# A change to a kernel

A Trainium2 kernel in Tile for eight cores. Each change is traced through the code before it is run; then its result is given, and at the end why.

## The inputs

From the reference program:

~~~python
kernel_name = 'mk_macaron_d1_jaxref_r8_c31123'
_drawn_inputs = setup_float32
def setup_float32(seed: int=0):
    np.random.seed(seed)
    _w = jnp.asarray
    def _L0_attn_setup():
        import jax, jax.numpy as jnp
        import numpy as np
        HIDDEN = 128
        HEADS = 16
        HEAD_DIM = HIDDEN // HEADS
        key = jax.random.key(0)
        ks = jax.random.split(key, 9)
        s = 1.0 / np.sqrt(HIDDEN)
        def lin(kw, kb):
            W = jax.random.uniform(kw, (HIDDEN, HIDDEN), jnp.float32, -s, s)
            b = jax.random.uniform(kb, (HIDDEN,), jnp.float32, -s, s)
            return (W, b)
        Wq, bq = lin(ks[0], ks[1])
        Wk, bk = lin(ks[2], ks[3])
        Wv, bv = lin(ks[4], ks[5])
        Wo, bo = lin(ks[6], ks[7])
        x = jax.random.normal(ks[8], (2, 256, HIDDEN), jnp.float32)
        return {'x': x, 'Wq': Wq, 'bq': bq, 'Wk': Wk, 'bk': bk, 'Wv': Wv, 'bv': bv, 'Wo': Wo, 'bo': bo}
    _L0_attn_in = _L0_attn_setup()
    def _L0_ffn_setup():
        import jax, jax.numpy as jnp
        import numpy as np
        K = 2
        key = jax.random.key(0)
        ks = jax.random.split(key, 7)
        B, S, D, E = (2, 256, 128, 8)
        H = 4 * D
        sd = 1.0 / np.sqrt(D)
        sh = 1.0 / np.sqrt(H)
        return {'x': jax.random.normal(ks[0], (B, S, D), jnp.float32), 'Wr': jax.random.normal(ks[1], (D, E), jnp.float32) * sd, 'br': jax.random.normal(ks[2], (E,), jnp.float32) * sd, 'W1': jax.random.normal(ks[3], (E, D, H), jnp.float32) * sd, 'b1': jax.random.normal(ks[4], (E, H), jnp.float32) * sd, 'W2': jax.random.normal(ks[5], (E, H, D), jnp.float32) * sh, 'b2': jax.random.normal(ks[6], (E, D), jnp.float32) * sh}
    _L0_ffn_in = _L0_ffn_setup()
    _d = {'L0_attn_x': _L0_attn_in['x'], 'L0_attn_Wq': _L0_attn_in['Wq'], 'L0_attn_bq': _L0_attn_in['bq'], 'L0_attn_Wk': _L0_attn_in['Wk'], 'L0_attn_bk': _L0_attn_in['bk'], 'L0_attn_Wv': _L0_attn_in['Wv'], 'L0_attn_bv': _L0_attn_in['bv'], 'L0_attn_Wo': _L0_attn_in['Wo'], 'L0_attn_bo': _L0_attn_in['bo'], 'L0_ffn_Wr': _L0_ffn_in['Wr'], 'L0_ffn_br': _L0_ffn_in['br'], 'L0_ffn_W1': _L0_ffn_in['W1'], 'L0_ffn_b1': _L0_ffn_in['b1'], 'L0_ffn_W2': _L0_ffn_in['W2'], 'L0_ffn_b2': _L0_ffn_in['b2']}
    _x0 = _d['L0_attn_x']
    _d['L0_attn_x'] = jax.random.normal(jax.random.fold_in(jax.random.key(0), 1), (8, 512, 128), dtype=_x0.dtype)
    del _x0
    return _d
def setup_float32(seed=0):
    import zlib
    import numpy as np
    out = dict(_drawn_inputs(seed))
    spreads = {}
    factors = {'L0_attn_Wq': 2.751, 'L0_attn_bq': 8.0, 'L0_attn_Wk': 2.67, 'L0_attn_bk': 8.0}
    for name, (base, spread) in spreads.items():
        noise = np.random.default_rng([zlib.crc32(name.encode()), seed]).standard_normal(out[name].shape)
        drawn = base * np.exp(spread * noise) if base else spread * noise
        out[name] = jnp.asarray(drawn.astype(out[name].dtype))
    for name, factor in factors.items():
        out[name] = (out[name] * factor).astype(out[name].dtype)
    return out
def setup_inputs():
    return {k: jnp.asarray(v).astype(jnp.bfloat16) for k, v in setup_float32(0).items()}
~~~

## The kernel

This version passes the check below.

~~~python
import contextlib
import numpy as np
from concourse import mybir, bass
F32 = mybir.dt.float32
BF = mybir.dt.bfloat16
I32 = mybir.dt.int32
ACTF = mybir.ActivationFunctionType
OP = mybir.AluOpType
AX = mybir.AxisListType
ET = mybir.EngineType
P = 128
E = 8
S = 512
SCALE = float(1.0 / np.sqrt(8))
BOUND = 60.0
def input_shard_spec():
    return {"L0_attn_x": (("core_a", "core_b", "hbm"), None, None)}
def run(first, *others):
    while True:
        for _ in range(first[1]):
            try:
                next(first[0])
            except StopIteration:
                return
        for gen, n in others:
            for _ in range(n):
                next(gen, None)
def kernel(tc, ins, outs):
    nc = tc.nc
    out = outs[0]
    g = lambda n: ins["L0_" + n]
    with (
        tc.sbuf_pool(name="const", bufs=1) as cp,
        tc.sbuf_pool(name="big", bufs=1) as bp,
        tc.sbuf_pool(name="work", bufs=2) as wp,
        contextlib.ExitStack() as stack,
    ):
        stack.enter_context(tc.block(schedule_with_timeline_sim=True))
        nc.scalar.preload_act_table_set("natural_log_exp_and_others")
        BANKS = {"up": 3, "S": 3, "ph": 2, "ch": 1, "acc": 1, "po": 1, "acc3": 1, "acc4": 1, "up4": 2}
        phases = []
        def ps(tag, shape, dt=F32, name=None):
            pool = phases[-1]["outer" if "outer" in phases[-1] and tag in ("ph", "ch", "acc") else "pool"]
            return pool.tile(list(shape), dt, name=name or tag, tag=tag, bufs=BANKS[tag])
        xs = bp.tile([P, 4, P], BF, name="xs")
        nc.sync.dma_start(out=xs[:], in_=g("attn_x")[0].rearrange("(p c) d -> p c d", c=4))
        ident = cp.tile([P, P], BF, name="ident")
        identf = cp.tile([P, P], F32, name="identf")
        warm = cp.tile([P, 512], BF, name="warm")
        b2p = cp.tile([P, P], BF, name="b2p")
        brow = cp.tile([P, P], BF, name="brow")
        onesb = cp.tile([P, P], BF, name="onesb")
        eps = cp.tile([P, 1], F32, name="eps")
        nc.vector.memset(ident[:], 1.0)
        nc.vector.memset(warm[:], 0.0)
        nc.vector.memset(eps[:], 1e-5)
        nc.vector.memset(b2p[:], 0.0)
        nc.vector.memset(brow[:], 0.0)
        nc.vector.memset(onesb[:], 1.0)
        wr = cp.tile([P, E], BF, name="wr")
        brb = cp.tile([P, E], BF, name="brb")
        w1 = bp.tile([P, E, 512], BF, name="w1")
        w2 = bp.tile([P, E, 4, P], BF, name="w2")
        w1v = g("ffn_W1").rearrange("e d h -> d e h")
        w2v = g("ffn_W2").rearrange("e (p c) d -> p e c d", c=4)
        w1b = bp.tile([P, E, 512], BF, name="w1b")
        nc.scalar.dma_start(out=w1b[0:1], in_=warm[0:1].unsqueeze(1).to_broadcast([1, E, 512]))
        nc.scalar.dma_start(out=w1[0:1], in_=g("ffn_b1")[:, :].rearrange("(o e) h -> o e h", o=1))
        nc.scalar.dma_start(out=wr[:], in_=g("ffn_Wr")[:, :])
        nc.scalar.dma_start(out=brb[:], in_=g("ffn_br")[:].partition_broadcast(P))
        nc.scalar.dma_start(out=b2p[0:8], in_=g("ffn_b2")[:, :])
        for i in range(4):
            es = slice(2 * i, 2 * i + 2)
            nc.sync.dma_start(out=w1[1:P, es], in_=w1v[1:P, es])
            nc.sync.dma_start(out=w1b[1:P, es], in_=w1v[0:1, es].to_broadcast([P - 1, 2, 512]))
            nc.sync.dma_start(out=w2[:, es], in_=w2v[:, es])
        wqkvo = bp.tile([P, 4, P], BF, name="wqkvo")
        bvb = cp.tile([P, P], BF, name="bvb")
        bob = cp.tile([P, P], BF, name="bob")
        for i, n in enumerate(["Wq", "Wk", "Wv", "Wo"]):
            nc.sync.dma_start(out=wqkvo[:, i], in_=g("attn_" + n)[:, :])
        nc.sync.dma_start(out=brow[0:1], in_=g("attn_bq")[:].rearrange("(o p) -> o p", o=1))
        nc.sync.dma_start(out=brow[1:2], in_=g("attn_bk")[:].rearrange("(o p) -> o p", o=1))
        nc.sync.dma_start(out=bvb[:], in_=g("attn_bv")[:].partition_broadcast(P))
        nc.sync.dma_start(out=bob[:], in_=g("attn_bo")[:].partition_broadcast(P))
        sel = cp.tile([P, E, P], BF, name="sel")
        vaug = bp.tile([P, 4, 16, 9], BF, name="vaug")
        oslow = bp.tile([P, 4, P], BF, name="oslow")
        x1 = bp.tile([P, 4, P], F32, name="x1")
        x1b = bp.tile([P, 4, P], F32, name="x1b")
        x2 = bp.tile([P, 4, P], F32, name="x2")
        kT = bp.tile([P, S], BF, name="kT")
        qc = bp.tile([P, S], BF, name="qc")
        qm = bp.tile([P, 16, S], BF, name="qm")
        fin = bp.tile([P, 4, P], BF, name="fin")
        wrc = cp.tile([P, E], F32, name="wrc")
        bT = cp.tile([P, 2], F32, name="bT")
        wT = bp.tile([P, 4, P], BF, name="wT")
        w1c = bp.tile([P, E, 512], BF, name="w1c")
        mx = cp.tile([P, 4], F32, name="mx")
        flag = cp.tile([P, 1], I32, name="flag")
        is0 = cp.tile([P, 1], F32, name="is0")
        not0 = cp.tile([P, 1], F32, name="not0")
        nc.vector.memset(is0[:], 0.0)
        nc.vector.memset(is0[0:1], 1.0)
        nc.vector.memset(not0[:], 1.0)
        nc.vector.memset(not0[0:1], 0.0)
        def prep_w1(e, eng):
            eng.tensor_tensor(w1c[:, e], w1[:, e], w1b[:, e], OP.subtract)
        def ln_stats(src, n):
            st = wp.tile([P, n, 6], F32, name=f"st{n}")
            mv = wp.tile([P, n, 2], F32, name=f"mv{n}")
            for c in range(n):
                nc.vector.bn_stats(st[:, c], src[:, c])
            for c in range(n):
                nc.vector.bn_aggr(mv[:, c], st[:, c])
            lv = wp.tile([P, n], F32, name=f"lv{n}")
            nc.scalar.activation(lv[:], mv[:, :, 1], ACTF.Ln, bias=eps[:])
            rs = wp.tile([P, n], F32, name=f"rs{n}")
            nc.scalar.activation(rs[:], lv[:], ACTF.Exp, scale=-0.5)
            return rs, mv
        def normalized(src, n, rs, mv):
            xn = wp.tile([P, n, P], BF, name=f"xn{n}")
            for c in range(n):
                nc.vector.tensor_scalar(xn[:, c], src[:, c], mv[:, c, 0:1], rs[:, c:c + 1], OP.subtract, OP.mult)
            return xn
        def transposed(xn, n, pivot, name):
            pt = ps("ch", (P, n * P), BF, "pt")
            for c in range(n):
                nc.tensor.transpose(pt[:, c * P:(c + 1) * P], xn[:, c], ident[:])
            xT = wp.tile([P, n * P], BF, name=name + str(n))
            if pivot:
                nc.vector.tensor_scalar(xT[:], pt[:], not0[:], is0[:], OP.mult, OP.add)
            else:
                nc.vector.tensor_copy(xT[:], pt[:])
            return xT
        def router_in(src, n, f32):
            pt = ps("ch", (P, n * P), F32 if f32 else BF, "ptr")
            for c in range(n):
                nc.tensor.transpose(pt[:, c * P:(c + 1) * P], src[:, c], (identf if f32 else ident)[:])
            xT = wp.tile([P, n * P], F32, name=f"xT{n}{f32}")
            if f32:
                nc.vector.tensor_copy(xT[:], pt[:])
            else:
                nc.scalar.copy(xT[:], pt[:])
            return xT
        def router(xT, n, rs, res):
            pr = ps("ch", (P, n, E), F32, "pr")
            for c in range(n):
                nc.tensor.matmul(pr[:, c], xT[:, c * P:(c + 1) * P], wrc[:], start=True, stop=True)
            bc = [P, n, E]
            sc = wp.tile(bc, F32, name=f"sc{n}")
            m8 = wp.tile([P, n, 8], F32, name=f"m8{n}")
            ex = wp.tile(bc, F32, name=f"ex{n}")
            sm = wp.tile([P, n], F32, name=f"sm{n}")
            for c in range(n):
                nc.vector.scalar_tensor_tensor(sc[:, c], pr[:, c], rs[:, c:c + 1], brb[:], OP.mult, OP.add)
            for c in range(n):
                nc.vector.max(m8[:, c], sc[:, c])
            nc.vector.tensor_tensor(ex[:], sc[:], m8[:, :, 0:1].to_broadcast(bc), OP.subtract)
            nc.scalar.activation(ex[:], ex[:], ACTF.Exp)
            for c in range(n):
                nc.vector.scalar_tensor_tensor(ex[:, c], sc[:, c], m8[:, c, 1:2], ex[:, c], OP.is_ge, OP.mult)
            nc.vector.tensor_reduce(out=sm[:], in_=ex[:], axis=AX.X, op=OP.add)
            nc.vector.reciprocal(sm[:], sm[:])
            w = wp.tile(bc, F32, name=f"w{n}", bufs=3)
            nc.vector.scalar_tensor_tensor(w[:], ex[:], 0.5, sm[:].unsqueeze(2).to_broadcast(bc), OP.mult, OP.mult)
            res["w"] = w
            yield
        def ffn(res, n, src, dst, act, phtag="ph", accs=("acc",), off=0):
            N = n * P
            kk = 512 // N
            w1v4 = w1c[:].rearrange("p e (i k) -> p e i k", k=4)
            hts, box = {}, {"u": 0, "y": 0}
            sums = [wp.tile([P, n, P], F32, name=f"sums{n}{i}") for i in range(3 - n)]
            def up(e):
                hts[e] = hT = wp.tile([P, 4, N], BF, name=f"hT{n}", bufs=4)
                for k0 in range(0, 4, kk):
                    ph = ps(phtag, (P, kk, N), F32, "ph")
                    for k in range(kk):
                        nc.tensor.matmul(ph[:, k], w1v4[:, e, :, k0 + k], res["xo"][:, off * P:off * P + N], start=True, stop=True)
                    d = hT[:, k0:k0 + kk]
                    if box["u"] in act if isinstance(act, set) else box["u"] * act[0] % act[1] < act[0]:
                        nc.scalar.activation(d, ph[:], ACTF.Relu)
                    else:
                        nc.vector.tensor_scalar(d, ph[:], 0.0, None, OP.max)
                    box["u"] += 1
                    yield
            def down(e):
                if e % 2 == 0:
                    y = box["yt"] = ps(accs[box["y"] % len(accs)], (P, 2, n, P), F32, "y")
                    box["y"] += 1
                y = box["yt"]
                for k in range(4):
                    for c in range(n):
                        nc.tensor.matmul(y[:, e % 2, c], hts[e][:, k, c * P:(c + 1) * P], w2[:, e, k],
                                         start=(e % 2 == 0 and k == 0 and c == 0), stop=False, skip_group_check=True)
                nc.tensor.matmul(y[:, e % 2], sel[:, e], b2p[:].unsqueeze(1).to_broadcast([P, n, P]),
                                 start=False, stop=True, skip_group_check=True)
            def combine(e0):
                m, last = len(sums), e0 + 2 == E
                for e in (e0, e0 + 1):
                    for c in range(n):
                        acc = sums[0 if last else e % m][:, c]
                        y, w = box["yt"][:, e % 2, c], res["w"][:, off + c, e:e + 1]
                        if m == 2 and e == 1:
                            nc.vector.tensor_scalar(acc, y, w, None, OP.mult)
                        else:
                            nc.vector.scalar_tensor_tensor(dst[:, c] if e == E - 1 else acc, y, w,
                                                           acc if e else src[:, c], OP.mult, OP.add)
                if m == 2 and e0 + 4 == E:
                    nc.vector.tensor_tensor(sums[0][:], sums[0][:], sums[1][:], OP.add)
            for e in range(E):
                yield from up(e)
                if e:
                    down(e - 1)
                    yield
                if e and e % 2 == 0:
                    while "w" not in res:
                        yield
                    combine(e - 2)
                    yield
            down(E - 1)
            combine(E - 2)
            yield
        def weights(res):
            wgp = wp.tile([P, 2, P], BF, name="wgp")
            nc.gpsimd.memset(wgp[:], 0.0)
            while "w" not in res:
                yield
            nc.vector.tensor_copy(wgp[:, :, 0:E], res["w"][:])
            pw = ps("ch", (P, 256), BF, "pw")
            for c in range(2):
                nc.tensor.transpose(pw[:, c * P:(c + 1) * P], wgp[:, c], ident[:])
            res["wgT"] = wgT = wp.tile([P, 256], BF, name="wgT")
            nc.vector.tensor_copy(wgT[:], pw[:])
            yield
            res["wb"] = wb = wp.tile([P, E, 256], BF, name="wb")
            for e in range(0, E, 2):
                pb = ps("up", (P, 2, 256), F32, "pb")
                for i in range(2):
                    nc.tensor.matmul(pb[:, i], sel[:, e + i], wgT[:], start=True, stop=True)
                nc.vector.tensor_tensor(wb[:, e:e + 2, 0:P], pb[:, :, 0:P], res["xo"][:, 0:P].unsqueeze(1).to_broadcast([P, 2, P]),
                                        OP.mult)
                nc.scalar.copy(wb[:, e:e + 2, P:256], pb[:, :, P:256])
                yield
        def ffn_weighted(res, off, src, dst, act):
            ts = slice(off * P, (off + 1) * P)
            w1v4 = w1c[:].rearrange("p e (i k) -> p e i k", k=4)
            order, hts = range(E), {}
            acc = ps("acc", (P, P), F32, "acc")
            nc.tensor.matmul(acc[:], res["wgT"][:, ts], b2p[:], start=True, stop=False, skip_group_check=True)
            def down(e):
                for k in range(4):
                    nc.tensor.matmul(acc[:], hts[e][:, k], w2[:, e, k], start=False, stop=(k == 3 and e == order[-1]),
                                     skip_group_check=True)
            for i, e in enumerate(order):
                wt = res["wb"][:, e, ts]
                hts[e] = hT = wp.tile([P, 4, P], BF, name="hT1", bufs=4)
                ph = ps("ph", (P, 4, P), F32, "ph")
                for k in range(4):
                    nc.tensor.matmul(ph[:, k], w1v4[:, e, :, k], wt if act else res["xo"][:, ts], start=True, stop=True)
                if act:
                    nc.scalar.activation(hT[:], ph[:], ACTF.Relu)
                else:
                    nc.vector.scalar_tensor_tensor(hT[:], ph[:], 0.0, wt.unsqueeze(1).to_broadcast([P, 4, P]), OP.max, OP.mult)
                yield
                if i:
                    down(order[i - 1])
                    yield
            down(order[-1])
            nc.vector.tensor_tensor(dst[:, 0], acc[:], src[:, 0], OP.add)
            yield
        def head(src, n, f32, res):
            xT = router_in(src, n, f32)
            if not f32:
                yield
            rs, mv = ln_stats(src, n)
            if not f32:
                yield
            xn = normalized(src, n, rs, mv)
            if f32:
                yield
            res["xo"] = transposed(xn, n, True, f"xo{f32}")
            if not f32:
                yield
            yield from router(xT, n, rs, res)
        def hp(gen):
            while True:
                with tc.high_priority():
                    try:
                        next(gen)
                    except StopIteration:
                        return
                yield
        def drain(gen):
            for _ in gen:
                pass
        def qkv(c0, n, late=False):
            N = n * P
            cs = slice(c0, c0 + n)
            ts = slice(c0 * P, c0 * P + N)
            src = x1[:, cs]
            rs, mv = ln_stats(src, n)
            nc.gpsimd.tensor_tensor(x1b[:, cs], src, bob[:].unsqueeze(1).to_broadcast([P, n, P]), OP.add)
            xn = normalized(src, n, rs, mv)
            yield
            anT = transposed(xn, n, False, "anT")
            yield
            pq = ps("ch", (P, 2, N), F32, "pq")
            nc.tensor.matmul(pq[:, 0], wT[:, 0], anT[:], start=True, stop=True)
            nc.tensor.matmul(pq[:, 1], wT[:, 1], anT[:], start=True, stop=True)
            nc.scalar.activation(qc[:, ts], pq[:, 0], ACTF.Identity, bias=bT[:, 0:1])
            nc.vector.tensor_scalar(kT[:, ts], pq[:, 1], bT[:, 1:2], None, OP.add)
            pv = ps("ch", (P, n, P), F32, "pv")
            for c in range(n):
                nc.tensor.matmul(pv[:, c], anT[:, c * P:(c + 1) * P], wT[:, 2], start=True, stop=True)
            if not late:
                masks(c0, n, 0, 4)
            nc.vector.tensor_tensor(vaug[:, cs, :, 0:8], pv[:].rearrange("p c (h d) -> p c h d", d=8),
                                    bvb[:].rearrange("p (h d) -> p h d", d=8).unsqueeze(1).to_broadcast([P, n, 16, 8]),
                                    OP.add)
            if not late:
                masks(c0, n, 4, 16)
            yield
        def masks(c0, n, lo, hi):
            ts = slice(c0 * P, (c0 + n) * P)
            for h0 in range(lo, hi, 4):
                nc.vector.tensor_tensor(qm[:, h0:h0 + 4, ts], qc[:, ts].unsqueeze(1).to_broadcast([P, 4, n * P]),
                                        hmask[:, h0:h0 + 4, 0:n * P], OP.mult)
        def bounds(h):
            ts = slice(h * 256, (h + 1) * 256)
            sq = wp.tile([P, 2, 256], BF, name="sq")
            nc.vector.tensor_tensor(sq[:, 0], qc[:, ts], qc[:, ts], OP.mult)
            nc.vector.tensor_tensor(sq[:, 1], kT[:, ts], kT[:, ts], OP.mult)
            pn = ps("ch", (P, 2, 256), F32, "pn")
            nc.tensor.matmul(pn[:], hblk[:].rearrange("p h d -> p (h d)"), sq[:], start=True, stop=True)
            nc.vector.tensor_reduce(out=mx[:, 2 * h:2 * h + 2], in_=pn[:], axis=AX.X, op=OP.max)
        def check():
            m2 = wp.tile([P, 2], F32, name="m2")
            nc.vector.tensor_tensor(m2[:], mx[:, 0:2], mx[:, 2:4], OP.max)
            okb = wp.tile([P, 1], BF, name="okb")
            nc.vector.tensor_tensor(m2[:, 0:1], m2[:, 0:1], m2[:, 1:2], OP.mult)
            nc.vector.tensor_scalar(okb[:], m2[:, 0:1], BOUND * BOUND * 8.0, None, OP.is_le)
            pf = ps("ch", (P, 1), F32, "pf")
            nc.tensor.matmul(pf[:], onesb[:], okb[:], start=True, stop=True)
            nc.vector.tensor_scalar(flag[:], pf[:], 127.5, None, OP.is_lt)
        class Attn:
            def __init__(self, c0, n, bank, o0, width):
                self.c0, self.n, self.bank, self.o0, self.width, self.pend = c0, n, bank, o0, width, []
            def scores(self, kc, hs):
                n = self.n
                pT = wp.tile([P, len(hs), n * P], BF, name=f"pT{n}", bufs=12)
                sp = ps("S", (P, len(hs), n * P), F32, "sp")
                for i, h in enumerate(hs):
                    nc.tensor.matmul(sp[:, i], kT[:, kc * P:(kc + 1) * P], qm[:, h, self.c0 * P:(self.c0 + n) * P],
                                     start=True, stop=True)
                nc.scalar.activation(pT[:], sp[:], ACTF.Exp, scale=SCALE)
                return kc, hs, pT
            def values(self, kc, hs, pT):
                first = "po" not in self.bank
                if first:
                    self.bank["po"] = ps("po", (P, self.width, 16, 9), F32)
                for i, h in enumerate(hs):
                    for c in range(self.n):
                        nc.tensor.matmul(self.bank["po"][:, self.o0 + c, h], pT[:, i, c * P:(c + 1) * P], vaug[:, kc, h],
                                         start=first, stop=(kc == 3), skip_group_check=True)
                        first = False
            def steps(self, kcs, last=False):
                m = 4 // self.n
                u = 0
                for h0 in range(0, 16, m):
                    for kc in kcs:
                        self.pend.append(self.scores(kc, list(range(h0, h0 + m))))
                        if len(self.pend) > 4:
                            self.values(*self.pend.pop(0))
                        u += 1
                        if u % 2 == 0:
                            yield
                if last:
                    for u in self.pend:
                        self.values(*u)
                    yield
            def project(self):
                n, po = self.n, self.bank["po"][:, self.o0:self.o0 + self.n]
                cs = slice(self.c0, self.c0 + n)
                ri = wp.tile([P, n, 16], F32, name=f"ri{n}")
                nc.vector.reciprocal(ri[:], po[:, :, :, 8])
                on = wp.tile([P, n, P], BF, name=f"on{n}")
                nc.vector.tensor_tensor(on[:].rearrange("p c (h d) -> p c h d", d=8), po[:, :, :, 0:8],
                                        ri[:].unsqueeze(3).to_broadcast([P, n, 16, 8]), OP.mult)
                nc.vector.copy_predicated(on[:], flag[:].unsqueeze(2).to_broadcast([P, n, P]), oslow[:, cs])
                yield
                pt = ps("ch", (P, n * P), BF, "pto")
                for c in range(n):
                    nc.tensor.transpose(pt[:, c * P:(c + 1) * P], on[:, c], ident[:])
                oT = wp.tile([P, n * P], BF, name=f"oT{n}")
                nc.vector.tensor_copy(oT[:], pt[:])
                yield
                pa = ps("ch", (P, n, P), F32, "pa")
                for c in range(n):
                    nc.tensor.matmul(pa[:, c], oT[:, c * P:(c + 1) * P], wT[:, 3], start=True, stop=True)
                nc.vector.tensor_tensor(x2[:, cs], pa[:], x1b[:, cs], OP.add)
        def exact_attention():
            with tc.For_i(0, 4, 1) as c:
                with tc.For_i(0, 16, 1) as h:
                    qh = wp.tile([P, P], BF, name="qh")
                    nc.vector.tensor_scalar(qh[:], qc[:, bass.ds(c * P, P)], hsel[:, bass.ds(h, 1)], None, OP.mult)
                    vh = wp.tile([P, 4, 8], BF, name="vh")
                    nc.vector.tensor_copy(vh[:], vaug[:, :, bass.ds(h, 1), 0:8].rearrange("p k o d -> p k (o d)"))
                    sp = ps("S", (P, S), F32, "sps")
                    nc.tensor.matmul(sp[:], qh[:], kT[:], start=True, stop=True)
                    m = wp.tile([P, 1], F32, name="m")
                    nc.vector.tensor_reduce(out=m[:], in_=sp[:], axis=AX.X, op=OP.max)
                    nc.vector.tensor_scalar(m[:], m[:], -SCALE, None, OP.mult)
                    pr = wp.tile([P, S], BF, name="prs")
                    rsum = wp.tile([P, 1], F32, name="rsum")
                    nc.scalar.activation(pr[:], sp[:], ACTF.Exp, scale=SCALE, bias=m[:], accum_out=rsum[:])
                    pt = ps("ch", (P, S), BF, "pts")
                    for kc in range(4):
                        nc.tensor.transpose(pt[:, kc * P:(kc + 1) * P], pr[:, kc * P:(kc + 1) * P], ident[:])
                    pT = wp.tile([P, S], BF, name="pTs")
                    nc.vector.tensor_copy(pT[:], pt[:])
                    po = ps("ch", (P, 8), F32, "pos")
                    for kc in range(4):
                        nc.tensor.matmul(po[:], pT[:, kc * P:(kc + 1) * P], vh[:, kc], start=(kc == 0), stop=(kc == 3))
                    nc.vector.reciprocal(rsum[:], rsum[:])
                    nc.vector.tensor_scalar(oslow[:].rearrange("p c d -> p (c d)")[:, bass.ds(c * P + h * 8, 8)], po[:],
                                            rsum[:], None, OP.mult)
        A, B = {}, {}
        hsel = cp.tile([P, 16], F32, name="hsel")
        hblk = cp.tile([P, 16, 8], BF, name="hblk")
        hmask = cp.tile([P, 16, 256], BF, name="hmask")
        outer = stack.enter_context(tc.psum_pool(name="ps0", bufs=1, reuse_waits="tile"))
        with tc.psum_pool(name="ps1", bufs=1, reuse_waits="tile") as pool:
            phases.append({"outer": outer, "pool": pool})
            hA, hB = head(xs[:, 0:2], 2, False, A), head(xs[:, 2:4], 2, False, B)
            with tc.manual_schedule(engines={ET.PE, ET.Activation, ET.DVE, ET.Pool}):
                nc.gpsimd.affine_select(out=ident[:], in_=ident[:], pattern=[[-1, P]], compare_op=OP.is_equal,
                                        fill=0.0, base=0, channel_multiplier=1)
                nc.gpsimd.tensor_copy(sel[:], ident[:, 0:E].unsqueeze(2).to_broadcast([P, E, P]))
                pwarm = ps("acc", (P, 512), F32, "pwarm")
                def keep_warm(n):
                    for _ in range(n):
                        nc.tensor.matmul(pwarm[:], warm[:, :P], warm[:], start=True, stop=True)
                keep_warm(6)
                next(hA)
                keep_warm(5)
                next(hA)
                next(hA)
                keep_warm(2)
                prep_w1(0, nc.vector)
                pcw = ps("po", (P, E), F32, "pcw")
                nc.tensor.matmul(pcw[:], onesb[:], wr[:], start=True, stop=True)
                nc.vector.scalar_tensor_tensor(wrc[:], pcw[:], -1.0 / P, wr[:], OP.mult, OP.add)
                prep_w1(1, nc.vector)
                fA = ffn(A, 2, xs[:, 0:2], x1[:, 0:2], (7, 8), "up", ("acc", "po"))
                next(fA)
                next(fA)
                prep_w1(2, nc.gpsimd)
                next(hA)
                prep_w1(3, nc.vector)
                first = nc.vector.tensor_reduce(out=hsel[:], in_=ident[:].rearrange("p (h d) -> p h d", d=8), axis=AX.X, op=OP.add)
            next(hB)
            next(hB)
            def rest_of_prologue():
                for e in range(4, 8):
                    with tc.issue_after(first.ins):
                        prep_w1(e, nc.gpsimd if e in (4, 6, 7) else nc.vector)
                    yield
                    yield
                nc.gpsimd.tensor_copy(hmask[:], hsel[:].unsqueeze(2).to_broadcast([P, 16, 256]))
                nc.gpsimd.tensor_copy(identf[:], ident[:])
                nc.gpsimd.memset(vaug[:], 1.0)
                nc.gpsimd.memset(oslow[:], 0.0)
                nc.gpsimd.tensor_copy(hblk[:], hsel[:].unsqueeze(2).to_broadcast([P, 16, 8]))
                yield
                pb1 = ps("ch", (P, P), BF, "pb1")
                nc.tensor.transpose(pb1[:], brow[:], ident[:])
                nc.vector.tensor_copy(bT[:], pb1[:, 0:2])
                yield
                ptw = ps("ch", (P, 512), BF, "ptw")
                for i in range(4):
                    nc.tensor.transpose(ptw[:, i * P:(i + 1) * P], wqkvo[:, i], ident[:])
                nc.scalar.copy(wT[:].rearrange("p i o -> p (i o)"), ptw[:])
                yield
            rp = rest_of_prologue()
            wB = weights(B)
            for _ in range(8):
                next(fA)
                next(fA)
                next(rp, None)
                next(rp, None)
                next(hB, None)
            drain(hB)
            next(wB)
            run((fA, 2), (rp, 2))
            drain(rp)
            drain(wB)
            fB0 = ffn_weighted(B, 0, xs[:, 2:3], x1[:, 2:3], True)
            fB1 = ffn_weighted(B, 1, xs[:, 3:4], x1[:, 3:4], False)
            for _ in range(3):
                next(fB0)
        ordered = lambda: contextlib.nullcontext()
        bank01, bank2 = {}, {}
        a0, a1, a2 = Attn(0, 2, bank01, 0, 3), Attn(2, 1, bank01, 2, 3), Attn(3, 1, bank2, 0, 1)
        C, D, F = {}, {}, {}
        def chain(a, c0, n, res):
            yield from a.project()
            yield from head(x2[:, c0:c0 + n], n, True, res)
        def second(c0, n, res, act, *tags):
            while "xo" not in res:
                yield
            yield from ffn(res, n, x2[:, c0:c0 + n], fin[:, c0:c0 + n], act, *tags)
        ch0, ch1, ch2 = hp(chain(a0, 0, 2, C)), hp(chain(a1, 2, 1, D)), hp(chain(a2, 3, 1, F))
        fC = second(0, 2, C, {0, 4, 8, 10, 11, 13, 14, 15})
        fD, fF = second(2, 1, D, (3, 4), "ph", ("acc3",)), second(3, 1, F, (5, 8), "up4", ("acc4", "acc", "ch", "acc3"))
        with tc.psum_pool(name="ps2b", bufs=1, reuse_waits="tile") as pool:
            phases.append({"outer": outer, "pool": pool})
            run((hp(qkv(0, 2)), 1), (fB0, 3))
            a0s = a0.steps([0, 1])
            run((fB0, 4), (a0s, 1))
            run((hp(qkv(2, 1, True)), 1), (fB1, 4), (a0s, 1))
            run((fB1, 6), (a0s, 1))
            q3 = hp(qkv(3, 1, True))
            next(q3)
            bounds(0)
            masks(2, 1, 0, 16)
            drain(a0s)
            a0s, a1s = a0.steps([2]), a1.steps([0, 1, 2])
            run((q3, 1), (a0s, 1))
            drain(a0s)
            a0s = a0.steps([3], True)
            next(a0s)
            bounds(1)
            next(a0s)
            masks(3, 1, 0, 16)
            next(a0s)
            check()
            next(a0s)
            val = nc.values_load(flag[0:1, 0:1], engines=[ET.PE, ET.Activation, ET.DVE, ET.Pool, ET.SP],
                                 min_val=0, max_val=1)
            with tc.If(val != 0):
                exact_attention()
            drain(a0s)
            run((a1s, 1), (ch0, 1))
            run((a1.steps([3], True), 1), (ch0, 1), (fC, 1))
            run((a2.steps([0, 1, 2, 3], True), 1), (ch0, 1), (ch1, 1), (fC, 2))
            next(ch2)
        with tc.psum_pool(name="ps3", bufs=1, reuse_waits="tile") as pool:
            phases.append({"outer": outer, "pool": pool})
            drain(ch1)
            while next(ch2, 0) != 0:
                next(fC, None)
                next(fD, None)
                next(fD, None)
            run((fC, 2), (fD, 2))
            run((fD, 3), (fF, 1))
            drain(fF)
        ov = out[:, :, :].rearrange("r (p c) d -> p r c d", c=4)
        for h in range(2):
            recv = bp.tile([P, E, 2, P], BF, name=f"recv{h}")
            for lo, hi in (((0, 2),), ((0, 1), (1, 2)))[h]:
                part = recv[:, :, lo:hi]
                with tc.collective(replica_groups=[list(range(8))], shared_outs=[part], sems=1) as cc:
                    (rsem,) = cc.sems
                    cc.remote_dma_broadcast_einops(part, fin[:, 2 * h + lo:2 * h + hi], remote_sem=rsem,
                                                   repeat="R p c d -> S p R c d")
                    cc.wait_inc(rsem, 16, acquire=[part])
            nc.sync.dma_start(out=ov[:, :, 2 * h:2 * h + 2], in_=recv[:])
~~~

## The check

Each version is built for the chip and then run in the instruction-level simulator with its race detector on. The run must end, and the outputs must be finite and agree with the reference within bounds. A version can fail by a data race, a semaphore race, a deadlock, NaN or inf, wrong values, a read of memory that it has not written, or a refusal by the build. The simulator fills memory that was never written with NaN and refuses most reads of bytes that still belong to an earlier tile. Tile gives a tile its slot at its first write; tiles of one tag take their slots in the order in which the code first writes them, while other ready work may be reordered; a deadlock over slots is found when the kernel is built.

## Change 1, to the kernel above

~~~diff
--- before.py
+++ after.py
@@ -353,7 +353,8 @@
                 pT = wp.tile([P, len(hs), n * P], BF, name=f"pT{n}", bufs=12)
                 sp = ps("S", (P, len(hs), n * P), F32, "sp")
                 for i, h in enumerate(hs):
-                    nc.tensor.matmul(sp[:, i], kT[:, kc * P:(kc + 1) * P], qm[:, h, self.c0 * P:(self.c0 + n) * P],
+                    rows = slice(h // 4 * 32, h // 4 * 32 + 32)
+                nc.tensor.matmul(sp[:, i], kT[rows, kc * P:(kc + 1) * P], qm[rows, h, self.c0 * P:(self.c0 + n) * P],
                                      start=True, stop=True)
                 nc.scalar.activation(pT[:], sp[:], ACTF.Exp, scale=SCALE)
                 return kc, hs, pT
@@ -371,7 +372,9 @@
                 u = 0
                 for h0 in range(0, 16, m):
                     for kc in kcs:
-                        self.pend.append(self.scores(kc, list(range(h0, h0 + m))))
+                        i0 = h0 // m
+                        hh = i0 % 4 * 4 + i0 // 4 * m
+                        self.pend.append(self.scores(kc, list(range(hh, hh + m))))
                         if len(self.pend) > 4:
                             self.values(*self.pend.pop(0))
                         u += 1
~~~

### Trace

1. The diff, hunk by hunk.
 - `Attn.scores`: `rows = slice(h // 4 * 32, h // 4 * 32 + 32)` becomes the body of `for i, h in enumerate(hs)`. The matmul into `sp[:, i]` (tag "S", three one-bank slots) now starts in the column of the `for` itself, and its operands are `kT[rows, ...]` and `qm[rows, h, ...]`.
 - `Attn.steps`: the head group starts at `hh = i0 % 4 * 4 + i0 // 4 * m` instead of `h0`.

2. Does the new head order visit every head once? For a0, n = 2 and m = 2, so i0 runs 0 to 7 and hh is 0, 4, 8, 12, 2, 6, 10, 14; with two heads each, that covers 0 to 15. For a1 and a2, m = 4, i0 runs 0 to 3 and hh is 0, 4, 8, 12. Each group lies within one block of four heads. The count of units and yields is unchanged. The order closes.

3. Are 32 rows enough for the contraction? `hsel` sums `ident` over groups of eight columns, so column h is 1 on partitions 8h to 8h+7. `masks` multiplies `qc` by that mask, so `qm[:, h]` is zero elsewhere. Head 5 gives rows 32:64 and uses partitions 40 to 47; head 15 gives 96:128 and uses 120 to 127. The dropped products are zeros, so the slice preserves the value.

4. Are the sliced operands legal? Both start at the same partition, 0, 32, 64 or 96, with K = 32. The Trainium skill's TensorE page lists exactly those starts for row tiles. The output covers 128 partitions within one bank. The PSUM hazard of different row tiles sharing one bank does not arise inside one `sp`, since the group shares one quadrant.

5. Does the reordering upset the accumulation in `po`? `values` sets `start=first` only on the first matmul of the bank; other heads write disjoint columns whose bits are then clear, so they overwrite first and later kc trips add. With hh = 4 second instead of 2, this still holds. For a1, `bank01` already contains "po", so no second clear occurs.

6. What does the loop issue now? Its body only assigns `rows`. After it, i and h keep their last values, and one matmul is issued per call. First a0 call: kc = 0, hs = [0, 1], `sp` is [128, 2, 256] fp32, 2048 bytes per partition. The matmul writes `sp[:, 1]` for h = 1, bytes 1024 to 2047. Nothing writes `sp[:, 0]`, bytes 0 to 1023. A middle call, hh = 12, again writes only `sp[:, 1]`, for h = 13; the last, hh = 14, only for h = 15. For a1 and a2, `sp` is [128, 4, 128] and only `sp[:, 3]` is written, leaving bytes 0 to 1535.

7. Is the unwritten part read? `nc.scalar.activation(pT[:], sp[:], ACTF.Exp, scale=SCALE)` reads all 2048 bytes on every call. No memset or other writer touches `sp`, whose only name lives in `scores`. So the very first activation of a0 reads 1024 bytes per partition that its tile never wrote.

8. What do those bytes hold? "S" comes from pool `ps2b`, with S = 3 and po = 1. The closed pool `ps1` held up = 3 and po = 1, beside the still open outer pool with ph = 2, ch = 1 and acc = 1. That fills eight banks both times, so "S" falls on banks used by ps1's tiles. There "up" carried full-bank `ph` and `pb` tiles, and "po" carried the full-bank `y` of `fA`. The stale half therefore belongs to an earlier tile rather than to never-written memory. Later trips reuse slots whose first half was written by no "S" tile either.

9. Could NaN or wrong values come first? Stale finite scores for the even heads would feed `values` through `pT[:, 0]`, giving wrong attention, but that follows the read. NaN would need a never-written bank, and step 8 points to written ones. Both follow from the same access and stand behind its refusal.

10. Weighing: head order, row slices and accumulation close. The dedented matmul leaves half, then three quarters, of each score tile unwritten, and the Exp reads it on every schedule, starting with a0's first call. The forecast is a refused read of bytes still holding another tile's data; NaN is the lesser alternative.

Verdict before the run: it reads memory that it has not written, or goes out of bounds (chance of passing: 2 in 100).

### Result

The version read memory that it had not written, or went out of bounds.

~~~text
concourse.bass_interp.WorkerFailure: Worker process crashed during simulation: 1 (exit code 1), 2 (exit code 1), 3 (exit code 1), 4 (exit code 1), 5 (exit code 1), 6 (exit code 1), 7 (exit code 1), 8 (exit code 1)
Worker 1 raised RuntimeError: Attempt to read data for psum tensor sp_635 (id: 48) accessed memory that's potentially conflicting with
- y_463 (line 44, id: 31)
(The other workers' errors are in this exception's `raised`, and on stderr.)
~~~

## Trying a fix

Steps 6 to 8 found this: the dedented matmul fills one slice of each score tile and `Exp` reads all of it. Worker 1's `sp_635` is such a tile, and `y_463` is the earlier tile in that bank. The matmul belongs inside the head loop.

~~~diff
--- before.py
+++ after.py
@@ -355,5 +355,5 @@
                 for i, h in enumerate(hs):
                     rows = slice(h // 4 * 32, h // 4 * 32 + 32)
-                nc.tensor.matmul(sp[:, i], kT[rows, kc * P:(kc + 1) * P], qm[rows, h, self.c0 * P:(self.c0 + n) * P],
+                    nc.tensor.matmul(sp[:, i], kT[rows, kc * P:(kc + 1) * P], qm[rows, h, self.c0 * P:(self.c0 + n) * P],
                                      start=True, stop=True)
                 nc.scalar.activation(pT[:], sp[:], ACTF.Exp, scale=SCALE)
~~~

Every `sp[:, i]` is now written before `Exp`: two slices of 1024 bytes for `a0`, four of 512 for `a1` and `a2`. The 32-row slices hold all nonzero products, and one `sp` uses one row group, so row tiles do not meet in its bank. A reused "S" slot waits for its reader. Space and tile counts stay the same. The remaining risk is the new head order in `po`, where only the first matmul clears the bits. Chance of passing: 93 in 100.

The patched version passed the check.

The run confirms that moving the matmul back into the head loop cures the fault, and that the new head order and the 32-row slices pass with it; the patched version was not run on a chip. The patch adds no ordering and gives up neither part of the change. `exact_attention` needs no mending: a single matmul fills all of `sps`.

## Why change 1 failed

The rule comes from the message and the stated check: most reads of bytes still held by an earlier tile are refused, and this read by `Exp` is one of them. Before the change the matmul stood in the loop over `hs`, so every `sp[:, i]` was written before the Exp.

A chip would be harmed too (not run). The Trainium skill's PSUM page says bytes that a matmul does not write keep their old data, so the Exp would turn stale values into weights for half of `a0`'s heads.

The trace in hindsight. The forecast before the first run was right. Steps 6 and 7 decided it.

Step 8 is false in one clause: "slots whose first half was written by no "S" tile either". The `sps` tile of `exact_attention` has tag "S", and its matmul fills [128, 512] fp32, all 2048 bytes, if the `tc.If` arm runs. The first `a0` calls precede that arm, so the finding stands.

The result settles the choice in steps 8 and 9: the stale bytes belonged to an earlier tile, not to never-written memory. The bank layout in step 8 was inferred; the message fits it. The patched version passed, which bears out steps 2, 3 and 5 on head order, row slices and accumulation, and no second fault showed.

To carry over. When a hunk adds a line to a loop and touches the statement below it, check that statement's indentation and count the bytes its trips write against the bytes the next whole-tile read takes.
